# A change to a kernel

A Trainium2 kernel in Tile for eight cores. Each change is traced through the code before it is run; then its result is given, and at the end why.

## The inputs

From the reference program:

~~~python
kernel_name = 'mk_macaron_d1_jaxref_r8_fc11b5'
_drawn_inputs = setup_float32
def setup_float32(seed: int=0):
    np.random.seed(seed)
    _w = jnp.asarray
    def _L0_attn_setup():
        import math
        import jax, jax.numpy as jnp
        import numpy as np
        EMBED_DIM = 128
        NUM_HEADS = 16
        HEAD_DIM = EMBED_DIM // NUM_HEADS
        def _xavier(key, fan_in, fan_out):
            lim = math.sqrt(6.0 / (fan_in + fan_out))
            return jax.random.uniform(key, (fan_out, fan_in), jnp.float32, -lim, lim)
        key = jax.random.key(0)
        kx, kq, kk, kv, ko = jax.random.split(key, 5)
        B, L = (4, 256)
        x = jax.random.normal(kx, (B, L, EMBED_DIM), jnp.float32)
        return {'x': x, 'wq': _xavier(kq, EMBED_DIM, EMBED_DIM), 'bq': jnp.zeros((EMBED_DIM,), jnp.float32), 'wk': _xavier(kk, EMBED_DIM, EMBED_DIM), 'bk': jnp.zeros((EMBED_DIM,), jnp.float32), 'wv': _xavier(kv, EMBED_DIM, EMBED_DIM), 'bv': jnp.zeros((EMBED_DIM,), jnp.float32), 'wo': _xavier(ko, EMBED_DIM, EMBED_DIM), 'bo': jnp.zeros((EMBED_DIM,), jnp.float32)}
    _L0_attn_in = _L0_attn_setup()
    def _L0_ffn_setup():
        import jax, jax.numpy as jnp
        import numpy as np
        EMB = 128
        FF = 4 * EMB
        def _ternary(w):
            scale = jnp.maximum(jnp.mean(jnp.abs(w)), 1e-08)
            w_t = jnp.clip(jnp.round(w / scale), -1.0, 1.0)
            return w + jax.lax.stop_gradient(w_t - w)
        key = jax.random.key(0)
        kx, k1, k2, kb1, kb2 = jax.random.split(key, 5)
        x = jax.random.normal(kx, (4, 256, EMB), dtype=jnp.float32)
        lim1 = 1.0 / np.sqrt(EMB)
        lim2 = 1.0 / np.sqrt(FF)
        W1 = jax.random.uniform(k1, (FF, EMB), jnp.float32, -lim1, lim1)
        b1 = jax.random.uniform(kb1, (FF,), jnp.float32, -lim1, lim1)
        W2 = jax.random.uniform(k2, (EMB, FF), jnp.float32, -lim2, lim2)
        b2 = jax.random.uniform(kb2, (EMB,), jnp.float32, -lim2, lim2)
        return {'x': x, 'W1': W1, 'b1': b1, 'W2': W2, 'b2': b2}
    _L0_ffn_in = _L0_ffn_setup()
    _d = {'L0_attn_x': _L0_attn_in['x'], 'L0_attn_wq': _L0_attn_in['wq'], 'L0_attn_bq': _L0_attn_in['bq'], 'L0_attn_wk': _L0_attn_in['wk'], 'L0_attn_bk': _L0_attn_in['bk'], 'L0_attn_wv': _L0_attn_in['wv'], 'L0_attn_bv': _L0_attn_in['bv'], 'L0_attn_wo': _L0_attn_in['wo'], 'L0_attn_bo': _L0_attn_in['bo'], 'L0_ffn_W1': _L0_ffn_in['W1'], 'L0_ffn_b1': _L0_ffn_in['b1'], 'L0_ffn_W2': _L0_ffn_in['W2'], 'L0_ffn_b2': _L0_ffn_in['b2']}
    _x0 = _d['L0_attn_x']
    _d['L0_attn_x'] = jax.random.normal(jax.random.fold_in(jax.random.key(0), 1), (16, 512, 128), dtype=_x0.dtype)
    del _x0
    return _d
def setup_float32(seed=0):
    import zlib
    import numpy as np
    out = dict(_drawn_inputs(seed))
    spreads = {'L0_attn_bq': (0.0, 0.8),
     'L0_attn_bk': (0.0, 2.0),
     'L0_attn_bv': (0.0, 0.8),
     'L0_attn_bo': (0.0, 2.0)}
    factors = {'L0_attn_wq': 8.0,
     'L0_attn_wk': 8.0,
     'L0_attn_wv': 8.0,
     'L0_attn_wo': 8.0,
     'L0_ffn_b1': 8.0,
     'L0_ffn_b2': 64.0}
    for name, (base, spread) in spreads.items():
        noise = np.random.default_rng([zlib.crc32(name.encode()), seed]).standard_normal(out[name].shape)
        drawn = base * np.exp(spread * noise) if base else spread * noise
        out[name] = jnp.asarray(drawn.astype(out[name].dtype))
    for name, factor in factors.items():
        out[name] = (out[name] * factor).astype(out[name].dtype)
    return out
def setup_inputs():
    return {k: jnp.asarray(v).astype(jnp.bfloat16) for k, v in setup_float32(0).items()}
~~~

## The kernel

This version passes the check below. Parts that the changes do not touch are left out, as marked.

~~~python
import concourse.bass as bass
import concourse.tile as tile
from concourse import mybir
from concourse.masks import make_identity
F32 = mybir.dt.float32
F16 = mybir.dt.float16
U32 = mybir.dt.uint32
I32 = mybir.dt.int32
U16 = mybir.dt.uint16
BF16 = mybir.dt.bfloat16
ALU = mybir.AluOpType
ACT = mybir.ActivationFunctionType
AX = mybir.AxisListType
MS = 64.0
SHIFT = 70.0
ZMAX = 1e33
def input_shard_spec():
    return {"L0_attn_x": (("core_a", "core_b", "hbm"), None, None)}
def kernel(tc, ins, outs):
    nc = tc.nc
    x, out = ins["L0_attn_x"], outs[0]
    NB = x.shape[0]
    E = mybir.EngineType
    with (
        tc.tile_pool(name="const", bufs=1) as cp,
        tc.tile_pool(name="work", bufs=2) as wp,
        tc.tile_pool(name="pp", bufs=7) as pp,
        tc.tile_pool(name="psS", bufs=2, space=bass.MemoryType.PSUM) as psS,
        tc.tile_pool(name="psM", bufs=3, space=bass.MemoryType.PSUM) as psM,
        tc.manual_schedule(engines={E.PE, E.Activation, E.DVE, E.Pool}),
    ):
        xin = [cp.tile([128, 4, 128], BF16, name=f"xin{b}") for b in range(NB)]
        xv = [x[b].rearrange("(p c) d -> p c d", c=4) for b in range(NB)]
        w1 = cp.tile([128, 4, 128], BF16, name="w1")
        w2 = cp.tile([128, 512], BF16, name="w2")
        wl = {n: cp.tile([128, 128], BF16, name=n) for n in ("wq", "wk", "wv", "wo")}
        b1b = cp.tile([128, 4], BF16, name="b1b")
        b2b = cp.tile([128, 128], BF16, name="b2b")
        bob = cp.tile([128, 128], BF16, name="bob")
        brow = cp.tile([1, 1, 128], BF16, name="brow")
        bvc = cp.tile([128, 1], BF16, name="bvc")
# ... lines 42 to 53 left out
        wz = cp.tile([128, 512], BF16, name="wz")
        nc.vector.memset(wz[:].bitcast(U32), 0)
        def warm(n):
            pw = psM.tile([128, 512], F32, tag="A", name="pw")
            for _ in range(n):
                nc.tensor.matmul(out=pw[:], lhsT=wz[:, 0:128], rhs=wz[:], start=True, stop=True)
        idb = cp.tile([128, 128], BF16, name="idb")
        make_identity(nc, idb[:])
        nhalf = cp.tile([128, 4], F32, name="nhalf")
        nc.gpsimd.memset(nhalf[:], -0.5)
        wqk = cp.tile([128, 2, 2, 8, 16], BF16, name="wqk")
        nc.vector.memset(wqk[:].rearrange("p a g j i -> p (a g j i)").bitcast(U32), 0)
        nmax = []
        for i in range(2):
            t = cp.tile([128, 2, 16, 16], BF16, name=f"nmax{i}")
            nc.vector.memset(t[:].rearrange("p a h i -> p (a h i)").bitcast(U32), 0)
            nmax.append(t)
        onesf = cp.tile([128, 128], F32, name="onesf")
        nc.vector.memset(onesf[:], 1.0 / 65536.0)
        c256 = cp.tile([128, 128], BF16, name="c256")
        nc.vector.memset(c256[:], 1.0 / 256.0)
        c128 = cp.tile([128, 128], BF16, name="c128")
        nc.vector.memset(c128[:], 1.0 / 128.0)
        browp = cp.tile([1, 3, 16, 16], F16, name="browp")
        nc.vector.memset(browp[:].rearrange("p a h i -> p (a h i)").bitcast(U32), 0)
        idh = cp.tile([128, 128], F16, name="idh")
        nc.gpsimd.tensor_copy(out=idh[:], in_=idb[:])
        vx = cp.tile([128, NB * 16, 4, 9], F16, name="vx")
        nc.gpsimd.memset(vx[:, :, :, 8:9], 1.0)
        kt = []
        for b in range(NB):
            t = cp.tile([128, 4, 16, 16], F16, name=f"kt{b}")
            nc.gpsimd.memset(t[:].rearrange("p c h i -> p (c h i)").bitcast(U32), 0)
            kt.append(t)
        negm = cp.tile([128, 1], F16, name="negm")
        nc.gpsimd.memset(negm[:], -1.0 / 512.0)
        def stats(st, xs, c):
            nc.vector.bn_stats(out=st[:, c, :], in_=xs[:, c, :])
        def rstd(mv, st, rs, c0, n):
            for c in range(c0, c0 + n):
                nc.vector.bn_aggr(out=mv[:, c, :], in_=st[:, c, :])
            nc.gpsimd.tensor_scalar(out=rs[:, c0 : c0 + n], in0=mv[:, c0 : c0 + n, 1], scalar1=1.0, scalar2=1e-5, op0=ALU.mult, op1=ALU.add)
            nc.gpsimd.tensor_tensor(out=rs[:, c0 : c0 + n], in0=rs[:, c0 : c0 + n], in1=nhalf[:, :n], op=ALU.pow)
        def ln_tiles(n, tag):
            return [wp.tile([128, n, k] if k else [128, n], F32, tag=f"{tag}{nm}", name=nm) for nm, k in (("st", 6), ("mv", 2), ("rs", 0))]
        def ln_stats(xs, n, tag):
            st, mv, rs = ln_tiles(n, tag)
            for c0 in range(0, n, 2):
                stats(st, xs, c0)
                stats(st, xs, c0 + 1)
                rstd(mv, st, rs, c0, 2)
            return mv, rs
        def normalize(xs, n, tag, mv, rs, eng):
            xn = wp.tile([128, n, 128], F16, tag=tag + "xn", name="xn")
            for c in range(n):
                eng.tensor_scalar(out=xn[:, c, :], in0=xs[:, c, :], scalar1=mv[:, c, 0:1], scalar2=rs[:, c : c + 1],
                                  op0=ALU.subtract, op1=ALU.mult)
            return xn
        def turn(xn, n):
            ptt = psM.tile([128, n, 128], F16, tag="A", name="ptt")
            for c in range(n):
                nc.tensor.transpose(ptt[:, c, :], xn[:, c, :], idh[:])
            return ptt
        def ln_apply(xs, n, tag, mv, rs, xT=None):
            ptt = turn(normalize(xs, n, tag, mv, rs, nc.vector), n)
            if xT is None:
                xT = cp.tile([128, n, 128], F16, name=tag + "xT")
            nc.vector.tensor_copy(out=xT[:], in_=ptt[:])
            return xT
        def hidden(xT, n, tag):
            hs = wp.tile([128, 4, n, 128], F16, tag=tag + "h", name="hs")
            per = 1 if n == 4 else 2
            for c0 in range(0, 4, per):
                ph = psS.tile([128, per, n * 128], F32, tag="S", name="ph")
                for c in range(c0, c0 + per):
                    nc.tensor.matmul(out=ph[:, c - c0, :], lhsT=w1T[:, c, :], rhs=xT.rearrange("p n t -> p (n t)"), start=True, stop=True)
                for c in range(c0, c0 + per):
                    nc.scalar.activation(out=hs[:, c].rearrange("p n t -> p (n t)"), in_=ph[:, c - c0, :], func=ACT.Gelu, bias=b1f[:, c : c + 1])
                yield hs
        def all_of(gen):
            r = None
            for r in gen:
                pass
            return r
        def project_out(hs, n, py, resid):
            nc.tensor.matmul(out=py[:], lhsT=c256[:], rhs=b2b[:].unsqueeze(1).to_broadcast([128, n, 128]), start=True, stop=False)
            if resid is not None:
                nc.tensor.matmul(out=py[:], lhsT=idb[:], rhs=resid, start=False, stop=False)
            yield
            for c in range(4):
                for t in range(n):
                    nc.tensor.matmul(out=py[:, t, :], lhsT=hs[:, c, t, :], rhs=w2T[:, c, :], start=False, stop=(c == 3 and t == n - 1))
                yield
        wsum = cp.tile([128, 2], F32, name="wsum")
        thr = cp.tile([128, 2], F32, name="thr")
        nthr = cp.tile([128, 2], F32, name="nthr")
        def tern_sum(w, i, name):
            junk = cp.tile([128, 512], BF16, name=name + "j")
            nc.scalar.activation(out=junk[:], in_=w, func=ACT.Abs, accum_out=wsum[:, i : i + 1])
            pm = psM.tile([128, 512], F32, tag="A", name="pm")
            nc.tensor.matmul(out=pm[:, 0:1], lhsT=onesf[:], rhs=wsum[:, i : i + 1], start=True, stop=True)
            return pm
        def tern_cut(w, i, val, name, pm, between=None):
            nc.vector.tensor_scalar(out=thr[:, i : i + 1], in0=pm[:, 0:1], scalar1=1e-8, scalar2=0.5, op0=ALU.max, op1=ALU.mult)
            nc.vector.tensor_scalar(out=nthr[:, i : i + 1], in0=thr[:, i : i + 1], scalar1=-1.0, scalar2=None, op0=ALU.mult)
            pos = cp.tile([128, 512], BF16, name=name + "p")
            nc.vector.tensor_scalar(out=pos[:], in0=w, scalar1=thr[:, i : i + 1], scalar2=val, op0=ALU.is_gt, op1=ALU.mult)
            if between is not None:
                between()
            neg = cp.tile([128, 512], BF16, name=name + "n")
            nc.vector.tensor_scalar(out=neg[:], in0=w, scalar1=nthr[:, i : i + 1], scalar2=val, op0=ALU.is_lt, op1=ALU.mult)
            t = cp.tile([128, 512], BF16, name=name + "t")
            nc.vector.tensor_tensor(out=t[:], in0=pos[:], in1=neg[:], op=ALU.subtract)
            return t
# ... lines 168 to 174 left out
        b1f = cp.tile([128, 4], F32, name="b1f")
        nc.gpsimd.tensor_copy(out=b1f[:], in_=b1b[:])
        xn0 = wp.tile([128, 4, 128], F16, tag="l10xn", name="xn")
        nmr = cp.tile([128, 4], F32, name="nmr")
        def apply0(c0):
            nc.vector.scalar_tensor_tensor(out=nmr[:, c0 : c0 + 2], in0=mv0[:, c0 : c0 + 2, 0], scalar=-1.0, in1=rs0[:, c0 : c0 + 2], op0=ALU.mult, op1=ALU.mult)
            for c in range(c0, c0 + 2):
                nc.scalar.activation(out=xn0[:, c, :], in_=xin[0][:, c, :], func=ACT.Identity, scale=rs0[:, c : c + 1], bias=nmr[:, c : c + 1])
# ... lines 183 to 189 left out
        w1T = cp.tile([128, 4, 128], F16, name="w1T")
        pt = psM.tile([128, 4, 128], BF16, tag="A", name="pt1")
# ... lines 192 to 194 left out
        ptt = turn(xn0, 4)
        xT1 = [cp.tile([128, 4, 128], F16, name=f"l1{b}xT") for b in range(NB)]
# ... lines 197 to 200 left out
        py0 = psM.tile([128, 4, 128], F32, tag="po", bufs=1, name="py0")
# ... lines 202 to 205 left out
        w2T = cp.tile([128, 4, 128], F16, name="w2T")
        pt = psM.tile([128, 4, 128], BF16, tag="A", name="pt2")
# ... lines 208 to 211 left out
        ptt = turn(xn1, 4)
# ... lines 213 to 216 left out
        for _ in range(3):
# ... lines 218 to 221 left out
        pt = psM.tile([128, 4, 128], BF16, tag="A", name="pt3")
        for i, n in enumerate(("wq", "wk", "wv", "wo")):
            nc.tensor.transpose(pt[:, i, :], wl[n][:], idb[:])
        ids = cp.tile([128, 128], BF16, name="ids")
        nc.gpsimd.tensor_scalar(out=ids[:], in0=idb[:], scalar1=1.0 / MS, scalar2=0.0, op0=ALU.mult, op1=ALU.add)
        one1 = cp.tile([1, 1], F16, name="one1")
# ... lines 228 to 232 left out
        pb = psM.tile([128, 512], F32, tag="A", name="pb")
# ... lines 234 to 238 left out
        mv, rs = ln_stats(py0, 4, "l20")
# ... lines 240 to 245 left out
        wkvo = cp.tile([128, 3, 128], BF16, name="wkvo")
        nc.vector.tensor_copy(out=wkvo[:], in_=pt[:, 1:4, :])
        bqk = cp.tile([128, 6], F32, name="bqk")
        nc.vector.tensor_copy(out=bqk[:], in_=pb[:, 0:6])
        mask = cp.tile([128, 8], F32, name="mask")
        nc.vector.tensor_reduce(out=mask[:], in_=idb[:].rearrange("p (j i) -> p j i", j=8), axis=AX.X, op=ALU.add)
        bvb = cp.tile([128, 128], BF16, name="bvb")
        nc.gpsimd.tensor_copy(out=bvb[:], in_=bvc[:].to_broadcast([128, 128]))
        nc.scalar.preload_act_table_set("exp_and_others")
        py1 = psM.tile([128, 4, 128], F32, tag="A", name="py1")
        all_of(project_out(hs1, 4, py1, xin[1][:]))
        xn = normalize(py0, 4, "l20", mv, rs, nc.vector)
        x1 = [cp.tile([128, 4, 128], F32, name=f"x1_{b}") for b in range(NB)]
        nc.scalar.copy(out=x1[0][:], in_=py0[:])
        kT = [cp.tile([128, 2, 512], F16, name=f"k{b}") for b in range(NB)]
        kBD = cp.tile([128, NB * 16, 512], F16, name="kBD")
        kS = cp.tile([128, NB * 16, 128], F16, name="kS")
        qA = cp.tile([128, NB * 2, 512], F16, name="qA")
        xTs = [cp.tile([128, 4, 128], F16, name=f"xT2{b}") for b in range(NB)]
        xTc = [cp.tile([128, 4, 128], F16, name=f"xTc{b}") for b in range(NB)]
        def center(b, xn):
            pm = psM.tile([128, 512], F32, tag="A", name="pmean")
            for c in range(4):
                nc.tensor.matmul(out=pm[:, 0:1], lhsT=xn[:, c, :], rhs=negm[:], start=(c == 0), stop=(c == 3))
            nxb = wp.tile([128, 1], F32, tag="nxb", name="nxb")
            nc.vector.tensor_copy(out=nxb[:], in_=pm[:, 0:1])
            return nxb
        def project(b, i, g, on_act):
            dst = (qA[:, 2 * b + g, :], kT[b][:, g, :])[i]
            src = (xTs, xTc)[i][b]
            pq = psM.tile([128, 512], F32, tag="A", name="pq")
            nc.tensor.matmul(out=pq[:], lhsT=wqk[:, i, g].rearrange("p j i -> p (j i)"),
                             rhs=src[:].rearrange("p n t -> p (n t)"), start=True, stop=True)
            bias = bqk[:, i * 2 + g : i * 2 + g + 1]
            if on_act is None:
                nc.vector.tensor_scalar(out=dst[:, 0:256], in0=pq[:, 0:256], scalar1=bias, scalar2=None, op0=ALU.add)
                nc.scalar.activation(out=dst[:, 256:512], in_=pq[:, 256:512], func=ACT.Identity, bias=bias)
            elif on_act:
                nc.scalar.activation(out=dst, in_=pq[:], func=ACT.Identity, bias=bias)
            else:
                nc.vector.tensor_scalar(out=dst, in0=pq[:], scalar1=bias, scalar2=None, op0=ALU.add)
        def spread(b, h, eng):
            eng.tensor_scalar(out=kBD[:, 16 * b + h, :], in0=kT[b][:, h // 8, :], scalar1=mask[:, h % 8 : h % 8 + 1], scalar2=0.0, op0=ALU.mult, op1=ALU.add)
        def key_rows(b, on_act):
            pk = psM.tile([128, 4, 128], F32, tag="A", name="pk")
            for c in range(4):
                nc.tensor.matmul(out=pk[:, c, :], lhsT=xTc[b][:, c, :], rhs=wkvo[:, 0, :], start=True, stop=True)
            sq = wp.tile([128, 4, 16, 8], F32, tag="sq", name="sq")
            src = pk[:].rearrange("p c (h i) -> p c h i", h=16)
            if on_act:
                nc.scalar.activation(out=sq[:].rearrange("p c h i -> p c (h i)"), in_=pk[:], func=ACT.Square)
                nc.scalar.copy(out=kt[b][:].rearrange("p c h i -> p (c h) i")[:, :, 0:8], in_=pk[:].rearrange("p c (h i) -> p (c h) i", h=16))
            else:
                nc.vector.tensor_copy(out=kt[b][:, :, :, 0:8], in_=src)
                nc.gpsimd.tensor_tensor(out=sq[:], in0=kt[b][:, :, :, 0:8], in1=kt[b][:, :, :, 0:8], op=ALU.mult)
            return sq
        def select(b, sq):
            k = kt[b]
            n = wp.tile([128, 4, 16], F32, tag="n", name="n")
            nc.vector.tensor_reduce(out=n[:], in_=sq[:], axis=AX.X, op=ALU.add)
            yield
            m = wp.tile([128, 2, 16], U16, tag="m", name="m")
            nc.vector.tensor_tensor(out=m[:], in0=n[:, 2:4], in1=n[:, 0:2], op=ALU.is_gt)
            n2 = wp.tile([128, 2, 16], F32, tag="n2", name="n2")
            nc.vector.tensor_tensor(out=n2[:], in0=n[:, 2:4], in1=n[:, 0:2], op=ALU.max)
            nc.vector.copy_predicated(out=k[:, 0:2, :, 0:8], mask=m[:].unsqueeze(3).to_broadcast([128, 2, 16, 8]), data=k[:, 2:4, :, 0:8])
            yield
            m2 = wp.tile([128, 16], U16, tag="m2", name="m2")
            nc.vector.tensor_tensor(out=m2[:], in0=n2[:, 1], in1=n2[:, 0], op=ALU.is_gt)
            nc.vector.copy_predicated(out=k[:, 0, :, 0:8], mask=m2[:].unsqueeze(2).to_broadcast([128, 16, 8]), data=k[:, 1, :, 0:8])
            yield
            ptt = psM.tile([128, 2, 128], F16, tag="A", name="pks")
            for g in range(2):
                nc.tensor.transpose(ptt[:, g, :], k[:, 0, 8 * g : 8 * g + 8, :].rearrange("p j i -> p (j i)"), idh[:])
            ks = wp.tile([128, 2, 128], F16, tag="ks", name="ks")
            nc.vector.tensor_copy(out=ks[:], in_=ptt[:])
            return ks
        def spread_s(b, ks, h, eng):
            eng.tensor_scalar(out=kS[:, 16 * b + h, :], in0=ks[:, h // 8, :], scalar1=mask[:, h % 8 : h % 8 + 1], scalar2=0.0, op0=ALU.mult, op1=ALU.add)
        def values(b, on_act):
            pv = psM.tile([128, 4, 128], F32, tag="A", name="pv")
            for c in range(4):
                nc.tensor.matmul(out=pv[:, c, :], lhsT=xTs[b][:, c, :], rhs=wkvo[:, 1, :], start=True, stop=True)
            for c in range(4):
                src = pv[:, c].rearrange("p (h i) -> p h i", h=16)
                dst = vx[:, 16 * b : 16 * b + 16, c, 0:8]
                if on_act:
                    nc.scalar.copy(out=dst, in_=src)
                else:
                    nc.vector.tensor_copy(out=dst, in_=src)
        units = [(0, 0, 2), (0, 2, 2), (1, 0, 2), (1, 2, 1), (1, 3, 1)]
        LAST = units[-1]
        items = [(u, tuple(range(h, h + 2 // u[2]))) for u in units for h in range(0, 16, 2 // u[2])]
        qBt, pos_, Ps = {}, {}, {}
        x2 = {u: cp.tile([128, u[2], 128], F32, name=f"x2{i}") for i, u in enumerate(units)}
        xT3t = [cp.tile([128, 4, 128], F16, name=f"xT3{b}") for b in range(NB)]
        xT3 = {(b, c0, n): xT3t[b][:, c0 : c0 + n, :] for b, c0, n in units}
        zmax = cp.tile([128, len(units)], F32, name="zmax")
        def search(u, h, w):
            b, c0, n = u
            nm = nmax[units.index(u) % 2]
            for qc in range(n):
                c = c0 + qc
                pa = psM.tile([128, w, 128], F32, tag="A", name="pa")
                nc.tensor.matmul(out=pa[:], lhsT=qA[:, 2 * b + h // 8, c * 128 : c * 128 + 128], rhs=kS[:, 16 * b + h : 16 * b + h + w, :], start=True, stop=True)
                nc.vector.tensor_reduce(out=nm[:, qc, h : h + w, 8], in_=pa[:], axis=AX.X, op=ALU.max, negate=True)
        def shifted(u, g, heads):
            b, c0, n = u
            nm = nmax[units.index(u) % 2]
            pq = psM.tile([128, n * 128], F32, tag="A", name="pqB")
            for qc in range(n):
                nc.tensor.matmul(out=pq[:, qc * 128 : qc * 128 + 128], lhsT=nm[:, qc, 8 * g : 8 * g + 8, :].rearrange("p j i -> p (j i)"),
                                 rhs=ids[:], start=True, stop=True)
            t = wp.tile([128, n * 128], F16, tag="qB", bufs=4, name="qB")
            nc.vector.scalar_tensor_tensor(out=t[:], in0=pq[:], scalar=bqk[:, 4 + g : 5 + g], in1=qA[:, 2 * b + g, c0 * 128 : (c0 + n) * 128],
                                           op0=ALU.add, op1=ALU.add)
            for h in heads:
                qBt[u, h] = t
        def scores(u, hs_):
            b, c0, n = u
            s = psS.tile([128, len(hs_), 4, n * 128], F32, tag="S", name="s")
            for i, h in enumerate(hs_):
                for kc in range(4):
                    nc.tensor.matmul(out=s[:, i, kc, :], lhsT=kBD[:, 16 * b + h, kc * 128 : kc * 128 + 128], rhs=qBt[u, h][:], start=True, stop=True)
            P = pp.tile([128, len(hs_), 4, n * 128], BF16, tag="P", name="P")
            nc.scalar.activation(out=P[:], in_=s[:], func=ACT.Exp)
            for i, h in enumerate(hs_):
                Ps[u, h] = P[:, i]
        def weigh(u, hs_):
            b, c0, n = u
            if hs_[0] == 0:
                pos_[u] = psM.tile([128, n, 16, 9], F32, tag="po", bufs=1, name="po")
            for h in hs_:
                for qc in range(n):
                    for kc in range(4):
                        nc.tensor.matmul(out=pos_[u][:, qc, h, :], lhsT=Ps[u, h][:, kc, qc * 128 : qc * 128 + 128],
                                         rhs=vx[:, 16 * b + h, kc, :], start=(kc == 0), stop=(kc == 3))
        def finish(u, po, check, eng):
            b, c0, n = u
            i = units.index(u)
            rz = wp.tile([128, n, 16], F32, tag="rz", name="rz")
            nc.vector.reciprocal(out=rz[:], in_=po[:, :, :, 8])
            on = wp.tile([128, n, 16, 8], F16, tag="on", name="on")
            nc.vector.tensor_tensor(out=on[:], in0=po[:, :, :, 0:8], in1=rz[:].unsqueeze(3).to_broadcast([128, n, 16, 8]), op=ALU.mult)
            if check:
                nc.vector.tensor_reduce(out=zmax[:, i : i + 1], in_=po[:, :, :, 8], axis=AX.XY, op=ALU.max)
            yield
            pz = psM.tile([128, n, 128], F32, tag="A", name="pz")
            nc.tensor.matmul(out=pz[:], lhsT=c128[:], rhs=bob[:].unsqueeze(1).to_broadcast([128, n, 128]), start=True, stop=False)
            nc.tensor.matmul(out=pz[:], lhsT=bvb[:], rhs=wkvo[:, 2, :].unsqueeze(1).to_broadcast([128, n, 128]), start=False, stop=False)
            ptt = psM.tile([128, n, 128], F16, tag="A", name="pot")
            for qc in range(n):
                nc.tensor.transpose(ptt[:, qc, :], on[:, qc].rearrange("p h i -> p (h i)"), idh[:])
            oT = wp.tile([128, n, 128], F16, tag="oT", name="oT")
            nc.vector.tensor_copy(out=oT[:], in_=ptt[:])
            yield
            for qc in range(n):
                nc.tensor.matmul(out=pz[:, qc, :], lhsT=oT[:, qc, :], rhs=wkvo[:, 2, :], start=False, stop=(qc == n - 1))
            nc.vector.tensor_tensor(out=x2[u][:], in0=pz[:], in1=x1[b][:, c0 : c0 + n, :], op=ALU.add)
            yield
            st, mv, rs = ln_tiles(n, "l3")
            for c in range(n):
                stats(st, x2[u], c)
            rstd(mv, st, rs, 0, n)
            yield
            xn = normalize(x2[u], n, "l3", mv, rs, eng)
            if eng is nc.gpsimd:
                yield
                yield
            yield
            ptt = turn(xn, n)
            nc.vector.tensor_copy(out=xT3[u], in_=ptt[:])
        def prepare(b):
            st, mv, rs = ln_tiles(4, f"l2{b}")
            for c in range(4):
                stats(st, x1[b], c)
                if c % 2:
                    yield
            rstd(mv, st, rs, 0, 4)
            yield
            yield
            xn = normalize(x1[b], 4, f"l2{b}", mv, rs, nc.gpsimd)
            for _ in range(5):
                yield
            ptt = turn(xn, 4)
            yield
            nxb = center(b, xn)
            nc.vector.tensor_copy(out=xTs[b][:], in_=ptt[:])
            yield
            nc.vector.tensor_scalar(out=xTc[b][:], in0=xTs[b][:], scalar1=nxb[:, 0:1], scalar2=None, op0=ALU.add)
            yield
            sq = key_rows(b, False)
            yield
            project(b, 1, 0, True)
            yield
            yield
            t = select(b, sq)
            for _ in range(3):
                next(t)
                yield
            try:
                next(t)
            except StopIteration as e:
                ks = e.value
            project(b, 0, 0, True)
            for h in range(8):
                spread_s(b, ks, h, nc.gpsimd)
            yield
            project(b, 1, 1, True)
            for h in range(8, 16):
                spread_s(b, ks, h, nc.gpsimd)
            yield
            project(b, 0, 1, True)
            yield
            for h in range(16):
                spread(b, h, nc.gpsimd)
            values(b, False)
        nm2 = cp.tile([128, 4, 8, 16], BF16, name="nm2")
        nc.gpsimd.memset(nm2[:].rearrange("p c h i -> p (c h i)").bitcast(U32), 0)
        def redo(us):
            pall = cp.tile([128, NB * 16, 4, 9], F32, name="pall")
            qs = cp.tile([128, 512], F16, name="qs")
            qc_ = cp.tile([128, 512], F16, name="qc_")
            kc_ = cp.tile([128, 512], F16, name="kc_")
            vc = cp.tile([128, 4, 9], F16, name="vc")
            mx = cp.tile([128, 4], BF16, name="mx")
            Pr = cp.tile([128, 4, 512], BF16, name="Pr")
            bs = sorted({u[0] for u in us})
            with tc.For_i(2 * bs[0], 2 * bs[-1] + 2, 1) as bg:
                nc.vector.tensor_copy(out=qc_[:], in_=qA[:, bass.ds(bg, 1), :].rearrange("p o k -> p (o k)"))
                with tc.For_i(0, 8, 1) as j:
                    nc.vector.tensor_copy(out=kc_[:], in_=kBD[:, bass.ds(bg * 8 + j, 1), :].rearrange("p o k -> p (o k)"))
                    for qc in range(4):
                        pa = psM.tile([128, 512], F32, tag="A", name="ra")
                        nc.tensor.matmul(out=pa[:], lhsT=qc_[:, qc * 128 : qc * 128 + 128], rhs=kc_[:], start=True, stop=True)
                        nc.vector.tensor_reduce(out=mx[:, qc : qc + 1], in_=pa[:], axis=AX.X, op=ALU.max, negate=True)
                    nc.vector.tensor_copy(out=nm2[:, :, bass.ds(j, 1), 8], in_=mx[:].unsqueeze(2))
                pq = psM.tile([128, 512], F32, tag="A", name="rqB")
                for qc in range(4):
                    nc.tensor.matmul(out=pq[:, qc * 128 : qc * 128 + 128], lhsT=nm2[:, qc].rearrange("p j i -> p (j i)"),
                                     rhs=ids[:], start=True, stop=True)
                nc.vector.tensor_tensor(out=qs[:], in0=pq[:], in1=qc_[:], op=ALU.add)
                with tc.For_i(0, 8, 1) as j:
                    nc.vector.tensor_copy(out=kc_[:], in_=kBD[:, bass.ds(bg * 8 + j, 1), :].rearrange("p o k -> p (o k)"))
                    nc.vector.tensor_copy(out=vc[:], in_=vx[:, bass.ds(bg * 8 + j, 1), :, :].rearrange("p o c i -> p (o c) i"))
                    for half in range(2):
                        s = psS.tile([128, 2, 512], F32, tag="S", name="rs")
                        for i in range(2):
                            kc = half * 2 + i
                            nc.tensor.matmul(out=s[:, i, :], lhsT=kc_[:, kc * 128 : kc * 128 + 128], rhs=qs[:], start=True, stop=True)
                        nc.scalar.activation(out=Pr[:, half * 2 : half * 2 + 2, :], in_=s[:], func=ACT.Exp)
                    po = psM.tile([128, 4, 9], F32, tag="A", name="rpo")
                    for qc in range(4):
                        for kc in range(4):
                            nc.tensor.matmul(out=po[:, qc, :], lhsT=Pr[:, kc, qc * 128 : qc * 128 + 128], rhs=vc[:, kc, :],
                                             start=(kc == 0), stop=(kc == 3))
                    nc.vector.tensor_copy(out=pall[:, bass.ds(bg * 8 + j, 1), :, :].rearrange("p o c i -> p (o c) i"), in_=po[:])
            for b, c0, n in us:
                all_of(finish((b, c0, n), pall[:, 16 * b : 16 * b + 16, c0 : c0 + n, :].rearrange("p h c i -> p c h i"), False, nc.vector))
        def flagged(i, n):
            big = wp.tile([128, n], F32, tag=f"big{i}", name="big")
            nc.vector.tensor_scalar(out=big[:], in0=zmax[:, i : i + n], scalar1=ZMAX, scalar2=None, op0=ALU.is_gt)
            pf = psM.tile([128, 512], F32, tag="A", name="pf")
            nc.tensor.matmul(out=pf[0:1, 0:n], lhsT=one_col[:], rhs=big[:], start=True, stop=True)
            flag = wp.tile([1, 1], I32, tag=f"flag{i}", name="flag")
            nc.vector.tensor_reduce(out=flag[:], in_=pf[0:1, 0:n], axis=AX.X, op=ALU.max)
            return flag
        def guard(flag, us):
            v = nc.values_load(flag[0:1, 0:1], skip_runtime_bounds_check_because="only compared with zero")
            with tc.If(v > 0, preferred_fallthrough_block=False):
                redo(us)
        one_col = cp.tile([128, 1], F32, name="one_col")
        nc.gpsimd.memset(one_col[:], 1.0)
        ptt = turn(xn, 4)
        nxb = center(0, xn)
        warm(2)
        nc.vector.tensor_copy(out=xTs[0][:], in_=ptt[:])
        nc.vector.tensor_scalar(out=xTc[0][:], in0=xTs[0][:], scalar1=nxb[:, 0:1], scalar2=None, op0=ALU.add)
        project(0, 0, 0, None)
        sq = key_rows(0, True)
        project(0, 1, 0, True)
        warm(4)
        sel = select(0, sq)
        next(sel)
        next(sel)
        next(sel)
        try:
            next(sel)
        except StopIteration as e:
            ks = e.value
        for h in range(2):
            spread_s(0, ks, h, nc.vector)
        plan = []
        blocks = [(units[0], range(8, 16))]
        blocks += [(u, range(g * 8, g * 8 + 8)) for u in units[1:] for g in range(2)]
        due = None
        for u, hs_ in blocks:
            if u == units[2] and due is not None:
                plan.append(due)
                due = None
            for h in hs_[::4]:
                plan.append((search, (u, h, 4), 2 * u[2]))
                if due is not None:
                    plan.append(due)
                    due = None
            due = (shifted, (u, hs_[0] // 8, hs_), 0)
        plan.append(due)
        nxt = 8
        def ahead():
            nonlocal nxt
            fn, args, n = plan.pop(0)
            fn(*args)
            nxt += n
        def target(k):
            return min(64 if k > 24 else 32, k + 14) if k > 5 else 8 + 2 * k
        search(units[0], 0, 2)
        spread(0, 0, nc.vector)
        spread(0, 1, nc.vector)
        shifted(units[0], 0, (0, 1))
        for h in range(2, 8):
            spread_s(0, ks, h, nc.vector)
        spread(0, 2, nc.vector)
        spread(0, 3, nc.vector)
        for h in range(4, 8):
            spread(0, h, nc.gpsimd)
        nc.scalar.copy(out=x1[1][:], in_=py1[:])
        start = {
            0: [lambda: search(units[0], 2, 2), lambda: shifted(units[0], 0, (2, 3)), lambda: project(0, 1, 1, True)],
            1: [lambda: search(units[0], 4, 4), lambda: project(0, 0, 1, False), lambda: values(0, True)],
            2: [lambda: shifted(units[0], 0, range(4, 8))],
        }
        background = [prepare(1)]
        last_bg = None
        ov = out.rearrange("(r b) (p c) d -> b p r c d", b=NB, c=4)
        def send(b, c0, n, py, us):
            m = cp.tile([128, n, 128], BF16, name=f"mine{b}{c0}")
            for u in us:
                part = slice(u[1] - c0, u[1] - c0 + u[2])
                nc.vector.tensor_tensor(out=m[:, part, :], in0=py[:, part, :], in1=x2[u][:], op=ALU.add)
            every = cp.tile([128, 8, n * 128], BF16, name=f"every{b}{c0}")
            with tc.collective(replica_groups=[list(range(8))], shared_outs=[every[:]], sems=1) as cc:
                (recv,) = cc.sems
                cc.remote_dma_broadcast_einops(every[:], m[:].rearrange("p n d -> p (n d)"), remote_sem=recv, repeat="R p f -> S p R f")
                cc.wait_inc(recv, 16, acquire=[every[:]])
            nc.sync.dma_start(out=ov[b][:, :, c0 : c0 + n, :], in_=every[:].rearrange("p r (c d) -> p r c d", c=n))
        def second():
            flag = flagged(0, 3)
            yield
            yield
            guard(flag, units[:3])
            yield
            nc.scalar.preload_act_table_set("gelu_and_others")
            hs = all_of(hidden(xT3t[0][:], 4, "f"))
            hs2 = all_of(hidden(xT3[units[2]], 2, "f2"))
            nc.scalar.preload_act_table_set("exp_and_others")
            yield
            py = psM.tile([128, 4, 128], F32, tag="A", name="py")
            all_of(project_out(hs, 4, py, None))
            send(0, 0, 4, py, units[:2])
            yield
            py = psM.tile([128, 2, 128], F32, tag="A", name="py")
            all_of(project_out(hs2, 2, py, None))
            send(1, 0, 2, py, units[2:3])
        waiting = []
        hold = 0
        for k, (u, h) in enumerate(items):
            scores(u, h)
            waiting.append((u, h))
            for f in start.get(k, ()):
                f()
            if k == 0:
                for h in range(8, 16):
                    spread_s(0, ks, h, nc.gpsimd)
                for h in range(8, 16):
                    spread(0, h, nc.gpsimd)
            while k > 1 and plan and (nxt < target(k) or (plan[0][2] == 0 and nxt <= target(k))):
                ahead()
            for i, t in enumerate(background[:2]):
                if i and t is last_bg:
                    break
                try:
                    next(t)
                except StopIteration:
                    background.remove(t)
            if hold:
                hold -= 1
                continue
            for _ in range(2):
                if len(waiting) > 2:
                    pu, ph = waiting.pop(0)
                    weigh(pu, ph)
                    if ph[-1] == 15:
                        t = finish(pu, pos_[pu], True, nc.vector if pu == units[3] else nc.gpsimd)
                        next(t)
                        background.insert(0, t)
                        if pu == units[2]:
                            last_bg = second()
                            background.append(last_bg)
                        hold = 2
                        break
        for t in background:
            all_of(t)
        guard(flagged(3, 1), units[3:4])
        for pu, ph in waiting:
            weigh(pu, ph)
        nc.scalar.preload_act_table_set("gelu_and_others")
        t = finish(LAST, pos_[LAST], True, nc.vector)
        next(t)
        next(t)
        flag = flagged(4, 1)
        next(t)
        hs = all_of(hidden(xT3[units[3]], 1, "f3"))
        all_of(t)
        py = psM.tile([128, 1, 128], F32, tag="A", name="py")
        all_of(project_out(hs, 1, py, None))
        send(1, 2, 1, py, units[3:4])
        guard(flag, [LAST])
        hs = all_of(hidden(xT3[LAST], 1, "f3"))
        py = psM.tile([128, 1, 128], F32, tag="A", name="py")
        all_of(project_out(hs, 1, py, None))
        send(1, 3, 1, py, [LAST])
~~~

## The check

Each version is built for the chip and then run in the instruction-level simulator with its race detector on. The run must end, and the outputs must be finite and agree with the reference within bounds. A version can fail by a data race, a semaphore race, a deadlock, NaN or inf, wrong values, a read of memory that it has not written, or a refusal by the build. The simulator fills memory that was never written with NaN and refuses most reads of bytes that still belong to an earlier tile. Tile gives a tile its slot at its first write; tiles of one tag take their slots in the order in which the code first writes them, while other ready work may be reordered; a deadlock over slots is found when the kernel is built. The race detector takes semaphore waits and drains, with what follows from them, as order. Queue order serves between TensorE's matmuls and transposes, except in the row-tile case below; on another engine it does not order a compute instruction's write after an earlier compute instruction's read, whatever the distance. It also counts as data races, when nothing orders them, two engines on one PSUM bank and 32-partition quadrant, reads included; two matmuls from different row tiles of one tiling mode into one bank and quadrant; and two Pool instructions in which different Q7 cores both read or both write the same 16 partitions, the cores being counted from each operand's start partition. A wait on an engine's compute instruction covers its earlier compute instructions. Most reads of SBUF or PSUM bytes last written under another tensor's name are refused, padding included.

## Change 1, to the kernel above

~~~diff
--- before.py
+++ after.py
@@ -92,7 +92,7 @@
         def rstd(mv, st, rs, c0, n):
             for c in range(c0, c0 + n):
                 nc.vector.bn_aggr(out=mv[:, c, :], in_=st[:, c, :])
-            nc.gpsimd.tensor_scalar(out=rs[:, c0 : c0 + n], in0=mv[:, c0 : c0 + n, 1], scalar1=1.0, scalar2=1e-5, op0=ALU.mult, op1=ALU.add)
+            nc.vector.tensor_scalar(out=rs[:, c0 : c0 + n], in0=mv[:, c0 : c0 + n, 1], scalar1=1e-5, scalar2=None, op0=ALU.add)
             nc.gpsimd.tensor_tensor(out=rs[:, c0 : c0 + n], in0=rs[:, c0 : c0 + n], in1=nhalf[:, :n], op=ALU.pow)
         def ln_tiles(n, tag):
             return [wp.tile([128, n, k] if k else [128, n], F32, tag=f"{tag}{nm}", name=nm) for nm, k in (("st", 6), ("mv", 2), ("rs", 0))]
@@ -297,7 +297,7 @@
                 nc.scalar.copy(out=kt[b][:].rearrange("p c h i -> p (c h) i")[:, :, 0:8], in_=pk[:].rearrange("p c (h i) -> p (c h) i", h=16))
             else:
                 nc.vector.tensor_copy(out=kt[b][:, :, :, 0:8], in_=src)
-                nc.gpsimd.tensor_tensor(out=sq[:], in0=kt[b][:, :, :, 0:8], in1=kt[b][:, :, :, 0:8], op=ALU.mult)
+                nc.vector.tensor_tensor(out=sq[:], in0=kt[b][:, :, :, 0:8], in1=kt[b][:, :, :, 0:8], op=ALU.mult)
             return sq
         def select(b, sq):
             k = kt[b]
@@ -380,7 +380,7 @@
                     for kc in range(4):
                         nc.tensor.matmul(out=pos_[u][:, qc, h, :], lhsT=Ps[u, h][:, kc, qc * 128 : qc * 128 + 128],
                                          rhs=vx[:, 16 * b + h, kc, :], start=(kc == 0), stop=(kc == 3))
-        def finish(u, po, check, eng):
+        def finish(u, po, check, lnt=None):
             b, c0, n = u
             i = units.index(u)
             rz = wp.tile([128, n, 16], F32, tag="rz", name="rz")
@@ -402,18 +402,17 @@
             for qc in range(n):
                 nc.tensor.matmul(out=pz[:, qc, :], lhsT=oT[:, qc, :], rhs=wkvo[:, 2, :], start=False, stop=(qc == n - 1))
             nc.vector.tensor_tensor(out=x2[u][:], in0=pz[:], in1=x1[b][:, c0 : c0 + n, :], op=ALU.add)
-            yield
-            st, mv, rs = ln_tiles(n, "l3")
+            st, mv, rs = lnt or ln_tiles(n, "l3")
             for c in range(n):
                 stats(st, x2[u], c)
             rstd(mv, st, rs, 0, n)
             yield
-            xn = normalize(x2[u], n, "l3", mv, rs, eng)
-            if eng is nc.gpsimd:
+            if lnt is None:
                 yield
-                yield
-            yield
-            ptt = turn(xn, n)
+                apply3(u, mv, rs)
+        def apply3(u, mv, rs):
+            n = u[2]
+            ptt = turn(normalize(x2[u], n, "l3", mv, rs, nc.vector), n)
             nc.vector.tensor_copy(out=xT3[u], in_=ptt[:])
         def prepare(b):
             st, mv, rs = ln_tiles(4, f"l2{b}")
@@ -428,41 +427,58 @@
             for _ in range(5):
                 yield
             ptt = turn(xn, 4)
-            yield
             nxb = center(b, xn)
             nc.vector.tensor_copy(out=xTs[b][:], in_=ptt[:])
-            yield
             nc.vector.tensor_scalar(out=xTc[b][:], in0=xTs[b][:], scalar1=nxb[:, 0:1], scalar2=None, op0=ALU.add)
             yield
             sq = key_rows(b, False)
             yield
-            project(b, 1, 0, True)
-            yield
-            yield
+            project(b, 1, 0, False)
+            later = list(range(16))
+            def key():
+                if later:
+                    spread(b, later.pop(0), nc.gpsimd)
             t = select(b, sq)
             for _ in range(3):
                 next(t)
+                key()
                 yield
+            project(b, 1, 1, False)
+            key()
+            yield
             try:
                 next(t)
             except StopIteration as e:
                 ks = e.value
-            project(b, 0, 0, True)
-            for h in range(8):
-                spread_s(b, ks, h, nc.gpsimd)
-            yield
-            project(b, 1, 1, True)
-            for h in range(8, 16):
-                spread_s(b, ks, h, nc.gpsimd)
-            yield
-            project(b, 0, 1, True)
-            yield
-            for h in range(16):
-                spread(b, h, nc.gpsimd)
+            key()
+            yield
+            project(b, 0, 0, False)
+            for h in range(4):
+                spread_s(b, ks, h, nc.vector)
+            key()
+            yield
+            for h in range(4, 8):
+                spread_s(b, ks, h, nc.vector)
+            key()
+            yield
+            project(b, 0, 1, False)
+            key()
+            yield
+            for h in range(8, 12):
+                spread_s(b, ks, h, nc.vector)
+            key()
+            yield
+            for h in range(12, 16):
+                spread_s(b, ks, h, nc.vector)
+            key()
+            yield
             values(b, False)
+            while later:
+                key()
+                yield
         nm2 = cp.tile([128, 4, 8, 16], BF16, name="nm2")
         nc.gpsimd.memset(nm2[:].rearrange("p c h i -> p (c h i)").bitcast(U32), 0)
-        def redo(us):
+        def redo(us, lnt):
             pall = cp.tile([128, NB * 16, 4, 9], F32, name="pall")
             qs = cp.tile([128, 512], F16, name="qs")
             qc_ = cp.tile([128, 512], F16, name="qc_")
@@ -501,7 +517,7 @@
                                              start=(kc == 0), stop=(kc == 3))
                     nc.vector.tensor_copy(out=pall[:, bass.ds(bg * 8 + j, 1), :, :].rearrange("p o c i -> p (o c) i"), in_=po[:])
             for b, c0, n in us:
-                all_of(finish((b, c0, n), pall[:, 16 * b : 16 * b + 16, c0 : c0 + n, :].rearrange("p h c i -> p c h i"), False, nc.vector))
+                all_of(finish((b, c0, n), pall[:, 16 * b : 16 * b + 16, c0 : c0 + n, :].rearrange("p h c i -> p c h i"), False, lnt))
         def flagged(i, n):
             big = wp.tile([128, n], F32, tag=f"big{i}", name="big")
             nc.vector.tensor_scalar(out=big[:], in0=zmax[:, i : i + n], scalar1=ZMAX, scalar2=None, op0=ALU.is_gt)
@@ -510,10 +526,11 @@
             flag = wp.tile([1, 1], I32, tag=f"flag{i}", name="flag")
             nc.vector.tensor_reduce(out=flag[:], in_=pf[0:1, 0:n], axis=AX.X, op=ALU.max)
             return flag
-        def guard(flag, us):
+        def guard(flag, us, table, lnt=None):
             v = nc.values_load(flag[0:1, 0:1], skip_runtime_bounds_check_because="only compared with zero")
             with tc.If(v > 0, preferred_fallthrough_block=False):
-                redo(us)
+                redo(us, lnt)
+                nc.scalar.preload_act_table_set(table)
         one_col = cp.tile([128, 1], F32, name="one_col")
         nc.gpsimd.memset(one_col[:], 1.0)
         ptt = turn(xn, 4)
@@ -521,19 +538,22 @@
         warm(2)
         nc.vector.tensor_copy(out=xTs[0][:], in_=ptt[:])
         nc.vector.tensor_scalar(out=xTc[0][:], in0=xTs[0][:], scalar1=nxb[:, 0:1], scalar2=None, op0=ALU.add)
+        sq = key_rows(0, True)
         project(0, 0, 0, None)
-        sq = key_rows(0, True)
         project(0, 1, 0, True)
         warm(4)
         sel = select(0, sq)
         next(sel)
         next(sel)
         next(sel)
+        spread(0, 0, nc.vector)
+        spread(0, 1, nc.vector)
         try:
             next(sel)
         except StopIteration as e:
             ks = e.value
-        for h in range(2):
+        warm(2)
+        for h in range(4):
             spread_s(0, ks, h, nc.vector)
         plan = []
         blocks = [(units[0], range(8, 16))]
@@ -557,43 +577,41 @@
             fn(*args)
             nxt += n
         def target(k):
-            return min(64 if k > 24 else 32, k + 14) if k > 5 else 8 + 2 * k
+            return min(64 if k > 25 else 32, k + 14) if k > 5 else 8 + 2 * k
         search(units[0], 0, 2)
-        spread(0, 0, nc.vector)
-        spread(0, 1, nc.vector)
         shifted(units[0], 0, (0, 1))
+        search(units[0], 2, 2)
+        for h in range(4, 8):
+            spread_s(0, ks, h, nc.vector)
         for h in range(2, 8):
-            spread_s(0, ks, h, nc.vector)
-        spread(0, 2, nc.vector)
-        spread(0, 3, nc.vector)
-        for h in range(4, 8):
             spread(0, h, nc.gpsimd)
         nc.scalar.copy(out=x1[1][:], in_=py1[:])
         start = {
-            0: [lambda: search(units[0], 2, 2), lambda: shifted(units[0], 0, (2, 3)), lambda: project(0, 1, 1, True)],
+            0: [lambda: shifted(units[0], 0, (2, 3)), lambda: project(0, 1, 1, True)],
             1: [lambda: search(units[0], 4, 4), lambda: project(0, 0, 1, False), lambda: values(0, True)],
             2: [lambda: shifted(units[0], 0, range(4, 8))],
         }
         background = [prepare(1)]
-        last_bg = None
         ov = out.rearrange("(r b) (p c) d -> b p r c d", b=NB, c=4)
-        def send(b, c0, n, py, us):
+        def mine(b, c0, n, py, us):
             m = cp.tile([128, n, 128], BF16, name=f"mine{b}{c0}")
             for u in us:
                 part = slice(u[1] - c0, u[1] - c0 + u[2])
                 nc.vector.tensor_tensor(out=m[:, part, :], in0=py[:, part, :], in1=x2[u][:], op=ALU.add)
+            return b, c0, n, m
+        def send(b, c0, n, m):
             every = cp.tile([128, 8, n * 128], BF16, name=f"every{b}{c0}")
             with tc.collective(replica_groups=[list(range(8))], shared_outs=[every[:]], sems=1) as cc:
                 (recv,) = cc.sems
                 cc.remote_dma_broadcast_einops(every[:], m[:].rearrange("p n d -> p (n d)"), remote_sem=recv, repeat="R p f -> S p R f")
                 cc.wait_inc(recv, 16, acquire=[every[:]])
             nc.sync.dma_start(out=ov[b][:, :, c0 : c0 + n, :], in_=every[:].rearrange("p r (c d) -> p r c d", c=n))
-        def second():
+        def second(t):
             flag = flagged(0, 3)
             yield
-            yield
-            guard(flag, units[:3])
-            yield
+            for _ in t:
+                yield
+            guard(flag, units[:3], "exp_and_others")
             nc.scalar.preload_act_table_set("gelu_and_others")
             hs = all_of(hidden(xT3t[0][:], 4, "f"))
             hs2 = all_of(hidden(xT3[units[2]], 2, "f2"))
@@ -601,11 +619,11 @@
             yield
             py = psM.tile([128, 4, 128], F32, tag="A", name="py")
             all_of(project_out(hs, 4, py, None))
-            send(0, 0, 4, py, units[:2])
+            send(*mine(0, 0, 4, py, units[:2]))
             yield
             py = psM.tile([128, 2, 128], F32, tag="A", name="py")
             all_of(project_out(hs2, 2, py, None))
-            send(1, 0, 2, py, units[2:3])
+            send(*mine(1, 0, 2, py, units[2:3]))
         waiting = []
         hold = 0
         for k, (u, h) in enumerate(items):
@@ -620,9 +638,7 @@
                     spread(0, h, nc.gpsimd)
             while k > 1 and plan and (nxt < target(k) or (plan[0][2] == 0 and nxt <= target(k))):
                 ahead()
-            for i, t in enumerate(background[:2]):
-                if i and t is last_bg:
-                    break
+            for t in background[:2]:
                 try:
                     next(t)
                 except StopIteration:
@@ -635,32 +651,33 @@
                     pu, ph = waiting.pop(0)
                     weigh(pu, ph)
                     if ph[-1] == 15:
-                        t = finish(pu, pos_[pu], True, nc.vector if pu == units[3] else nc.gpsimd)
+                        t = finish(pu, pos_[pu], True)
                         next(t)
-                        background.insert(0, t)
-                        if pu == units[2]:
-                            last_bg = second()
-                            background.append(last_bg)
+                        background.insert(0, second(t) if pu == units[2] else t)
+                        if pu == units[3]:
+                            flag3 = flagged(3, 1)
                         hold = 2
                         break
         for t in background:
             all_of(t)
-        guard(flagged(3, 1), units[3:4])
+        nc.scalar.preload_act_table_set("gelu_and_others")
+        guard(flag3, units[3:4], "gelu_and_others")
         for pu, ph in waiting:
             weigh(pu, ph)
-        nc.scalar.preload_act_table_set("gelu_and_others")
-        t = finish(LAST, pos_[LAST], True, nc.vector)
+        hs = all_of(hidden(xT3[units[3]], 1, "f3"))
+        lnt = ln_tiles(1, "l4")
+        t = finish(LAST, pos_[LAST], True, lnt)
         next(t)
         next(t)
         flag = flagged(4, 1)
         next(t)
-        hs = all_of(hidden(xT3[units[3]], 1, "f3"))
-        all_of(t)
         py = psM.tile([128, 1, 128], F32, tag="A", name="py")
         all_of(project_out(hs, 1, py, None))
-        send(1, 2, 1, py, units[3:4])
-        guard(flag, [LAST])
+        m = mine(1, 2, 1, py, units[3:4])
+        guard(flag, [LAST], "gelu_and_others", lnt)
+        apply3(LAST, *lnt[1:])
+        send(*m)
         hs = all_of(hidden(xT3[LAST], 1, "f3"))
         py = psM.tile([128, 1, 128], F32, tag="A", name="py")
         all_of(project_out(hs, 1, py, None))
-        send(1, 3, 1, py, [LAST])
+        send(*mine(1, 3, 1, py, [LAST]))
~~~

### Trace

1. Hunks in order.
 - `rstd`: the epsilon add moves from Pool to VectorE on `rs`; the power stays on Pool.
 - `key_rows`: the square into `sq` moves from Pool to VectorE.
 - `finish`: `eng` becomes `lnt`; a yield goes; the normalisation and turn move to `apply3`.
 - `prepare(1)`: yields removed and added, `spread` split into `key()`, projections and `spread_s` put on VectorE.
 - `redo`/`guard`: take `lnt` and `table`; a table preload closes the If.
 - Head: `key_rows(0)` goes first, spreads are reordered, `warm(2)` added, `search(units[0], 2, 2)` moved up.
 - `target`: the cap is lifted at k > 25 instead of k > 24.
 - `send` split into `mine` and `send`; `second` takes the finish generator.
 - Tail: `flag3` made early, gelu preload and `hidden` earlier, `lnt` tags `l4st/l4mv/l4rs`, `apply3(LAST)` after the guard.

2. `rstd`. `nc.vector.tensor_scalar(out=rs[...], in0=mv[:, c0:c0+n, 1], scalar1=1e-5, scalar2=None, op0=ALU.add)` is fp32 SBUF to SBUF with an immediate, legal on VectorE. The old form multiplied by 1.0 and then added the same constant, so the values agree. The Pool power reads `rs` in place after a VectorE write; this is an ordinary cross-engine dependency for which Tile places the wait.

3. `key_rows`. Both inputs of the new VectorE multiply are one `kt[b]` view, so they start in the same quadrant; the Trainium skill's Vector engine page ties the hang to inputs in different quadrants. The same engine wrote `kt` just before. Does that read after write lack an order? Tile tracks RAW between these instructions and generates the semaphores. Closed there. `select` later changes `kt` with `copy_predicated`, after `sq` is taken in code order, and `sq` is already a separate tile.

4. Loop counts. Units 0 to 2 give 16 items each (k = 0..47), units 3 and 4 give 8 each (k = 48..63). `prepare(1)` is stepped once per k, since `background[:2]` always holds it. Tracing its yields: k0, k1 statistics; k2 `rstd`; k3 empty; k4 normalisation; k5 to k8 empty; k9 turn, centre, `xTs`, `xTc`; k10 `key_rows`; k11 `project(1,1,0)`, first select step, spread 0; k12, k13 select, spreads 1, 2; k14 `project(1,1,1)`, spread 3; k15 `ks`, spread 4; k16 `project(1,0,0)`, `spread_s` 0–3, spread 5; k17 `spread_s` 4–7; k18 `project(1,0,1)`; k19 and k20 `spread_s` 8–15; k21 `values`, spread 10; then one spread per k, spread 15 at k26.

5. Is anything of batch 1 read before that? `plan` reaches unit 2 when `nxt` is 32. With `min(64 if k > 25 else 32, k + 14)` it stops at 32 through k25. At k26 the target is 40, so `search(units[2], 0, 4)` and `(…, 4, 4)` run; they need `kS` 16–23 and `qA` index 2, written by k17. `search(…, 8, 4)` at k27 needs `qA` index 3 (k18) and `kS` 24–27 (k19). `shifted` of group 0 comes at k30, where target is 44. `scores` of unit 2 begin at k32 and need `kBD` 16 and up, complete at k26. Its `weigh` starts later and needs `vx` from k21. Spread 8 uses `kT[1][:, 1, :]`, at k19, after k14. All are written first, under the right names.

6. Head. `key_rows(0, True)` reads `xTc[0]`, written the line before. `spread(0, 0)` and `(0, 1)` come after `project(0, 1, 0, True)` wrote `kT[0]`. `spread_s` 0–3 precede `search(units[0], 0, 2)` and `search(units[0], 2, 2)`; heads 4–7 precede `search(units[0], 4, 4)` at k1. The early `shifted(units[0], 0, (0, 1))` reads all eight heads of group 0 in `nmax0`; unsearched heads hold the memset zero and matter only to heads not registered in `qBt`. The following search writes heads 2, 3 after that read, a WAR that Tile orders. `scores` of head 2 at k2 find `qBt` from `shifted` at k0 and `kBD` 2 from Pool. `spread(0, 8..15)` still follow `project(0, 1, 1, True)` in trip k0.

7. Slots of psM tag A (three). `py1` holds one until `nc.scalar.copy(out=x1[1][:], in_=py1[:])`. Can the extra search before it block? Its `pa` tiles and the `pqB` tile each have one DVE reader issued in the same order as the PE writes, and none of those readers needs the copy. Two slots rotate. `warm(2)` writes one `pw` with no reader and frees on PE alone. At k9 `prepare` holds `ptt` and `pmean` only within the step. At k18 `pz` of unit 0 stays to k19, while `pot` and `pq` turn over in the other two slots. No cycle forms.

8. `finish` and `second`. Steady weighing lags by two, so unit 2's head 15 is weighed at k49, and `second(t)` enters `background`. k50: `flagged(0, 3)`, with `zmax` columns 0–2 all written, the last by `next(t)` at k49. k51: `pz`, `pot`, `oT`. k52: `x2`, statistics. k53: empty yield. k54: `apply3`, guard, both `hidden` calls. k55, k56: `py`, `send`. Does the guard share tag A with a live `pz`? Unit 3's last weigh comes at k57 after the hold of k50 and k51, so no `pz` is live at k54; `redo` has all three slots and needs at most two (`pz`, `pot`). `xT3t[0]` was filled by the earlier finishes.

9. Unit 3. At k57 `next(t)` writes `zmax` column 3, then `flag3 = flagged(3, 1)`. It has its own tags `big3` and `flag3`, so no other tile needs its slot before the tail reads it. Steps k58 to k61 complete the finish including `apply3`, so `xT3[units[3]]` exists before the tail. The inner loop iterates a slice copy, so removal is harmless.

10. Tables. The last `Exp` of `scores` is issued at k63, ahead of the gelu preload. `redo`'s `Exp` runs under gelu only in the If and ends with a preload of `table`; the later `hidden` sees gelu on both paths. In `second`, exp is active at the guard and is restored after `hidden`. The Trainium skill's ScalarE page says the back end puts a load before each activation that needs one, so the `Exp` inside the If has its load.

11. Tail. `lnt = ln_tiles(1, "l4")`; the third `next(t)` writes `x2[LAST]`, `st`, `mv`, `rs`. `lnt` is not None, so `apply3` is not run there. The taken If rewrites the same `x2` and `lnt` through `redo(us, lnt)`; then `apply3(LAST, *lnt[1:])` passes `mv, rs` in the right positions. On either path they are written before the read. `flagged(4, 1)` follows the first `next(t)`, which wrote column 4. `po` of LAST is read only in that first step, and in the If `pall` replaces it.

12. `mine` returns `b, c0, n, m`, and `send(*m)` unpacks them. `py` is read before the guard, so no A slot crosses it; the `m` tile is in the const pool under the unique name `mine12`. Both projections use tag `f3h`, two buffers: enough. The collective stays outside the If on every core, with the same semaphore lines. The new `l4` tiles add only tens of bytes per buffer.

13. Left out: lines such as 168–174 and 183–189, where the first LayerNorm is issued; the visible `rstd` keeps its arguments, so they need no change.

14. No fault was met. The riskiest new accesses are the k26 searches of batch 1, closed by `spread_s(b, ks, h, nc.vector)` at k16 to k20, and `apply3(LAST, *lnt[1:])`, closed by the unconditional third `next(t)`. The remaining doubt is in the builder's handling of the preload inside the If. A pass is expected.

Verdict before the run: it passes the check (chance of passing: 87 in 100).

### Result

The version passed the check.

## Why change 1 passed

A near version deadlocked:

~~~text
concourse.bass_interp.DeadlockException: Deadlock detected!
Tile ra_2437 (needed by I-2403, BassTileConditionalBlock from kernel.py::531) is waiting for a slot of tag 'A' of pool 'psM' (bufs=3); only 1 of that tag's slots is held (by py_2390), but this control-flow block can't start until as many are free as its body uses.
If the tiles on a line above must be live at the same time, raise bufs= for their tag or give some of them another tag.
Core 0, ins I-2515, InstTensorScalarPtr from kernel.py::109 deadlocked waiting for instruction I-2508, InstTensorTensor from kernel.py::404 to complete in instruction I-2515
[cut]
~~~

From that version to this one:

~~~diff
--- before.py
+++ after.py
@@ -594,9 +594,11 @@
         background = [prepare(1)]
         ov = out.rearrange("(r b) (p c) d -> b p r c d", b=NB, c=4)
-        def send(b, c0, n, py, us):
+        def mine(b, c0, n, py, us):
             m = cp.tile([128, n, 128], BF16, name=f"mine{b}{c0}")
             for u in us:
                 part = slice(u[1] - c0, u[1] - c0 + u[2])
                 nc.vector.tensor_tensor(out=m[:, part, :], in0=py[:, part, :], in1=x2[u][:], op=ALU.add)
+            return b, c0, n, m
+        def send(b, c0, n, m):
             every = cp.tile([128, 8, n * 128], BF16, name=f"every{b}{c0}")
             with tc.collective(replica_groups=[list(range(8))], shared_outs=[every[:]], sems=1) as cc:
@@ -618,9 +620,9 @@
             py = psM.tile([128, 4, 128], F32, tag="A", name="py")
             all_of(project_out(hs, 4, py, None))
-            send(0, 0, 4, py, units[:2])
+            send(*mine(0, 0, 4, py, units[:2]))
             yield
             py = psM.tile([128, 2, 128], F32, tag="A", name="py")
             all_of(project_out(hs2, 2, py, None))
-            send(1, 0, 2, py, units[2:3])
+            send(*mine(1, 0, 2, py, units[2:3]))
         waiting = []
         hold = 0
@@ -672,9 +674,10 @@
         py = psM.tile([128, 1, 128], F32, tag="A", name="py")
         all_of(project_out(hs, 1, py, None))
+        m = mine(1, 2, 1, py, units[3:4])
         guard(flag, [LAST], "gelu_and_others", lnt)
         apply3(LAST, *lnt[1:])
-        send(1, 2, 1, py, units[3:4])
+        send(*m)
         hs = all_of(hidden(xT3[LAST], 1, "f3"))
         py = psM.tile([128, 1, 128], F32, tag="A", name="py")
         all_of(project_out(hs, 1, py, None))
-        send(1, 3, 1, py, [LAST])
+        send(*mine(1, 3, 1, py, [LAST]))
~~~

The easiest place to break is the tail, where `py` for `units[3]` meets `guard(flag, [LAST], "gelu_and_others", lnt)`. `py` takes a slot of psM tag "A", and the body of that `If` also allocates from tag "A" (`ra`, `rqB`, `rpo`, `pz`, `pot`).

The deciding rule is in the near version's message: a control-flow block cannot start until as many slots of the tag are free as its body uses. The message shows bufs=3 and one slot held, by py_2390. Two free slots were therefore not enough, so the body counts all three.

In the near version, the only lines that read `py` were in `send(1, 2, 1, py, units[3:4])`, after the guard. `py` could not be released before the block, and the block could not start while `py` was held.

The passing version issues `m = mine(1, 2, 1, py, units[3:4])` before the guard. That VectorE add into the SBUF tile `m` is the last reader of `py`, so all three slots can be free when the block starts. `send(*m)` after the guard touches no PSUM.

The named pair, I-2515 waiting for I-2508, is likely `apply3`'s normalisation behind the `x2` add inside the blocked `If`.

The earlier guards also start clear: the one in `second` runs after the `x2` add has drained `pz` and `apply3` its own `ptt`, and the `flag3` guard follows `all_of(t)`.

On a chip. No chip run of this version is shown, and a pass in the simulator leaves that open.

The trace in hindsight. The forecast was right. Step 12 decided it: "`py` is read before the guard, so no A slot crosses it". It stated the fact without the rule that makes it vital, and step 14 did not rank it among the riskiest accesses.

Step 8 is false where it says `redo` "needs at most two (`pz`, `pot`)". Two may be live at once, but the near run waited with two of three free, so the block demands three. The conclusion at k54 stands, because no tag "A" tile is live there.

The recounted schedule agrees on the weighs at k17, k49 and k57 and on `spread` 15 at k26. Step 5 is false where it puts `shifted` of group 0 at k30: `plan` holds it right behind `search(units[2], 4, 4)` with cost 0, so it runs at k26, where `nxt` and the target are both 40. It still follows the searches it reads and precedes the `scores` at k32, so the conclusion stands. The pass settles step 14's doubt about the preload inside the `If` for the build; nothing printed shows whether the run entered that arm. Step 13 rested on left-out lines.

To carry over. To carry over, under `tc.manual_schedule` as here: when a guard with a conditional body is moved among PSUM tiles, check that every tile of a tag the body uses has its last use, read or write, before the guard, unless the tag has slots to spare beyond what the block demands, and count the slots the block demands at entry, not those live at once inside it.
